# A change to a kernel

A Trainium2 kernel in raw Bass. Each change is traced through the code before it is run; then its result is given, and at the end why.

## The inputs

The reference program's inputs, by name, type and shape:

~~~text
x: float32 [8, 512, 256]
ctx_1024: float32 [8, 1024, 256]
mask_1x1xSxS2_bk1: bool [1, 1, 512, 1024]
L0_xattn_w_q: float32 [256, 1024]
L0_xattn_w_k: float32 [256, 1024]
L0_xattn_w_v: float32 [256, 1024]
L0_xattn_w_o: float32 [1024, 256]
L0_ffn_kernel: float32 [256, 256]
L0_ffn_bias: float32 [256]
L0_ffn_a: float32 [256, 16]
L0_ffn_b: float32 [16, 256]
~~~

## The kernel

This version passes the check below. Parts that the changes do not touch are left out, as marked.

~~~python
import concourse.bass as bass
from concourse import mybir
from contextlib import ExitStack
fp32 = mybir.dt.float32
fp16 = mybir.dt.float16
i32 = mybir.dt.int32
u8 = mybir.dt.uint8
ALU = mybir.AluOpType
ACT = mybir.ActivationFunctionType
AX = mybir.AxisListType
P = 128
EPS = 1e-5
QMAX = 7.0
ROUND = 1.5 * 2.0 ** 23
LOWEST = -3.0e38
MASKED = -1.0e30
WINDOW = 160
REST = WINDOW - P
GROUP = P // REST
WS = 64.0
def xattn_ffn(nc, x, ctx_in, mask, w_q, w_k, w_v, w_o, kern, bias, lora_a, lora_b, out):
    B, S, D = x.shape
    K = ctx_in.shape[1]
    HD = w_q.shape[1]
    DH = 64
    H = HD // DH
    R = lora_a.shape[1]
    ST, KT, DT, HT = S // P, K // P, D // P, HD // P
    NG = H // GROUP
    SCALE = DH ** -0.5
    F_EXP = SCALE / (WS * WS)
# ... lines 32 to 39 left out
    with es:
        def sb(name, shape, dt=fp32):
            return es.enter_context(nc.sbuf_tensor(name, shape, dt))
        def sem(name):
            return es.enter_context(nc.semaphore(name))
        ident = sb("ident", [P, P])
# ... lines 46 to 56 left out
        mask_u8 = sb("mask_u8", [P, ST, K], u8)[:, :, :]
        flag = sb("flag", [P, 1], i32)
        span = sb("span", [P, 20])
        batch_row = sb("batch_row", [P, B, 2])
        key_rows = sb("key_rows", [P, B, 2], i32)
        wait_slot = sb("wait_slot", [P, 1])
        ARENA = 186 * 1024
        arena = sb("arena", [P, ARENA // 4])
        class Layout:
            def __init__(self):
                self.at = 0
            def take(self, shape, dt=fp32):
                n = 1
                for s in shape:
                    n *= s
                words = n if dt in (fp32, i32) else n // 2
                a = arena[:, self.at:self.at + words]
                self.at += words
                assert self.at * 4 <= ARENA, self.at * 4
                if dt != fp32:
                    a = a.bitcast(dt)
                names = [f"a{i}" for i in range(len(shape))]
                if len(shape) == 1:
                    return a
                return a.rearrange(f"p ({' '.join(names)}) -> p {' '.join(names)}",
                                   **{m: s for m, s in zip(names[1:], shape[1:])})
# ... lines 83 to 119 left out
        f_ffn_hi = f.take([DT, D], fp16)
        f_ffn_lo = f.take([DT, D], fp16)
        c_all = f.take([B, 2, D])
        c_in = f.take([2, D])
        x_in = f.take([ST, D])
        xn = f.take([ST, D])
        xT_hi = f.take([DT, S], fp16)
        xT_lo = f.take([DT, S], fp16)
        cT_hi = f.take([DT, 2, WINDOW], fp16)
        cT_lo = f.take([DT, 2, WINDOW], fp16)
        k_pair = f.take([HT, 2, WINDOW], fp16)
        q_pair_hi = f.take([HT, S], fp16)
        q_pair_lo = f.take([HT, S], fp16)
        f_k = [f.take([H, 2, WINDOW], fp16) for _ in range(2)]
# ... lines 134 to 154 left out
        x1 = f.take([D])
# ... lines 156 to 170 left out
        KEEP, REST_KEEP = 11, 12
        ps_a = es.enter_context(nc.psum_tensor("ps_a", [P, 2, 1024], fp32))
        gp_s = ps_a
        ps_b = [es.enter_context(nc.psum_tensor(f"ps_b{i}", [P, 512], fp32)) for i in range(4)]
# ... lines 175 to 232 left out
        gathered = [sem(f"gathered{i}") for i in range(2)]
        c_loaded = sem("c_loaded")
        f_chain = sem("f_chain")
        ln_var_made = sem("ln_var_made")
        ln_rstd_made = sem("ln_rstd_made")
        xn_made = sem("xn_made")
        item_made = sem("item_made")
        item_hi = sem("item_hi")
        item_done = sem("item_done")
        k_moved = sem("k_moved")
        q_moved = [sem(f"q_moved{i}") for i in range(NG)]
        scored = sem("scored")
        max_made = sem("max_made")
        exp_made = sem("exp_made")
        turned = sem("turned")
# ... lines 248 to 259 left out
        ITEMS = []
# ... lines 261 to 273 left out
        NI = len(ITEMS)
        assert NI % 2 == 0
        NU = ST * H
        TAIL = 5
        def item_evacuation(eng, kind, i, j, src, copy, scale_copy):
            if kind == "xT":
                return copy(g_xT[:, i, :], src[:, :])
            if kind == "cT":
                return copy(g_cT[:, i, j * 512:(j + 1) * 512], src[:, :])
            if kind == "q":
                return scale_copy(g_qT[:, i, :], src[:, :])
            if kind == "k":
                return copy(g_kT[:, i, j * 512:(j + 1) * 512], src[:, :])
            n = 512 // DH
            return copy(g_v[:, i, j * n:(j + 1) * n, 0:DH], src[:, :].rearrange("p (h d) -> p h d", h=n))
        NS = ST * NG
        NT = B * ST
        LAST = B * NS
        SLOTS = LAST + 2 * NG
        LANES = 3
        PROJ = [["c", "x0"], ["x1"], ["k0", "k1"], ["k2"],
                ["k3", "v0"], ["v1"], ["r0", "r1"], [],
                ["q0"], ["q1"], ["q2", "q3"], [],
                ["q4", "q5"], ["q6"], ["q7"], []]
        LATE = [[("o0", 1)], [("n", 2), ("o1", 1)], [("f", 2)], [("w", 1)]]
        K_TILES = 2
        ALL_PROJ = [i for slot in PROJ for i in slot]
        AHEAD = "q5"
        SPLIT = ("o0", "o1", "n")
        LOOP_AT, LOOP_END = 2 * NG, 2 * NG + 2 * NS * ((B - 2) // 2)
        def slot_items(k):
            proj = PROJ[k % NS] if k < LAST - NS else []
            late = [(name, k // NG - back) for name, back in LATE[k % NG] if 0 <= k // NG - back < NT]
            return proj, late
        def items_before(k):
            n = hi = len(ALL_PROJ)
            for j in range(k):
                proj, late = slot_items(j)
                n, hi = n + len(proj) + len(late), hi + len(proj) + sum(name in SPLIT for name, _ in late)
            return n, hi
        PAIR_ITEMS, PAIR_HI = [items_before(LOOP_AT + 2 * NS)[i] - items_before(LOOP_AT)[i] for i in range(2)]
        assert all(sum(map(len, slot_items(k))) <= LANES for k in range(SLOTS))
        assert PAIR_ITEMS % LANES == 0
        class Slot:
            def __init__(self, k, turn=None):
                self.k, self.turn = k, turn
                self.u, self.batch, self.par = k % NS, k // NS, k // NS % 2
                self.t, self.g = self.u // NG, self.u % NG
                self.proj, self.late = slot_items(k)
                self.norm_ahead = k < LAST - 2 * NS
            def before(self):
                return Slot(self.k - 1, self.turn)
            def bank(self, i):
                return (items_before(self.k)[0] + i) % LANES
            def per_pair(self, n, first):
                return first if self.turn is None else self.turn * n + first
            def slots(self, each, more=0):
                return self.per_pair(2 * NS * each, self.k * each + more)
            def batches(self, each, more):
                return self.per_pair(2 * each, self.batch * each + more)
            def tiles(self, tile, each, more):
                return self.per_pair(2 * ST * each, tile * each + more)
            def item(self, i, more=0):
                return self.per_pair(PAIR_ITEMS, items_before(self.k)[0] + i + more)
            def hi_item(self, i, more=0):
                return self.per_pair(PAIR_HI, items_before(self.k)[1] + i + more)
        def all_slots(eng, run):
            for k in range(SLOTS):
                run(Slot(k))
        class Start(Slot):
            def __init__(self):
                self.k, self.turn, self.batch, self.par, self.proj = -1, None, -1, 1, ALL_PROJ
            def item(self, i, more=0):
                return i + more
            hi_item = item
            def bank(self, i):
                return i % LANES
        W_ORDER = (1, 2, 0, 3)
        def split_low(eng, i):
            eng.wait_ge(scaled, W_ORDER.index(i) + 1)
            eng.tensor_tensor(w_lo[i], raw_w[i], w_hi[i], ALU.subtract).then_inc(split_lo[i], 1)
        def ffn_max(pool):
            pool.wait_ge(ffn_max_part, 1)
            nc.gpsimd.partition_all_reduce(ffn_scale[:, 1:2], ffn_scale[:, 0:1], P,
                                           bass.bass_isa.ReduceOp.max).then_inc(ffn_max_all, 1)
        def ffn_weights(dve):
            steps = [0]
            def link(ins):
                steps[0] += 1
                ins.then_inc(ffn_steps, 1)
                dve.wait_ge(ffn_steps, steps[0])
# ... lines 365 to 376 left out
        def fast_sp(sp):
            def move_keys(s, done):
                sp.wait_ge(item_done, done)
                dst = f_k[1 - s.par].rearrange("p (m e) i k -> p m e (i k)", e=2)
                src = k_pair.rearrange("p m i k -> p m (i k)")
                for half in range(2):
                    for e in range(2):
                        sp.dma_start(dst[half * DH:(half + 1) * DH, :, e, :],
                                     src[e * DH:(e + 1) * DH, :, :]).then_inc(k_moved, 16)
            def move_queries(s, done, grp):
                sp.wait_ge(item_done, done)
                dst = f_q[1 - s.par].rearrange("p (m e) q -> p m e q", e=2)
                m = slice(GROUP // 2 * grp, GROUP // 2 * (grp + 1))
                for e in range(2):
                    own, other = slice(e * DH, (e + 1) * DH), slice((1 - e) * DH, (2 - e) * DH)
                    sp.dma_start(dst[own, m, e, :], q_pair_hi[own, m, :]).then_inc(q_moved[grp], 16)
                    sp.dma_start(dst[other, m, e, :], q_pair_lo[own, m, :]).then_inc(q_moved[grp], 16)
            s = Start()
            sp.wait_ge(xn_made, ST)
            sp.dma_start(x_in, x_v[1]).then_inc(x_loaded, 16)
            move_keys(s, ALL_PROJ.index("k3") + 1)
            sp.wait_ge(gathered[1], 16 * 2 * (B - 1))
            sp.dma_start(c_in, c_all[:, 1]).then_inc(c_loaded, 16)
            for grp in range(NG):
                move_queries(s, ALL_PROJ.index(f"q{GROUP // 2 * (grp + 1) - 1}") + 1, grp)
            def slot(s):
                if "k3" in s.proj:
                    move_keys(s, s.item(len(s.proj)))
                if s.u == 8 and s.norm_ahead:
                    sp.wait_ge(xn_made, s.batches(ST, 2 * ST))
                    sp.dma_start(x_in, x_v[s.per_pair(2, s.batch + 2)]).then_inc(x_loaded, 16)
                    sp.dma_start(c_in, c_all[:, s.per_pair(2, s.batch + 2)]).then_inc(c_loaded, 16)
                for grp in range(NG):
                    if f"q{GROUP // 2 * (grp + 1) - 1}" in s.proj:
                        move_queries(s, s.item(len(s.proj)), grp)
                tile = s.k // NG
                if s.g == 2 and s.k < LAST:
                    if tile >= 2:
                        sp.wait_ge(t_var_made, s.tiles(tile, 1, -1))
                    sp.dma_start(x_res[:, tile % 2], xt_v[s.tiles(tile, 1, 0)]).then_inc(res_loaded[tile % 2], 16)
                if s.g == 3 and tile >= 2:
                    sp.wait_ge(out_made, s.tiles(tile, 1, -1))
                    sp.dma_start(outt_v[s.tiles(tile, 1, -2)], y[:, tile % 2]).then_inc(out_stored[tile % 2], 16)
            all_slots(sp, slot)
            for i in range(2):
                sp.wait_ge(out_stored[i], 16 * (B * ST // 2 + 1))
        def fast_pool(pool):
            for b in range(B):
                for j in range(2):
                    nc.gpsimd.indirect_dma_start(
                        out=c_in[:, j, :] if b == 0 else c_all[:, b, j, :], out_offset=None, in_=ctx_rows,
                        in_offset=bass.IndirectOffsetOnAxis(ap=key_rows[:, b, j:j + 1], axis=0)) \
                        .then_inc(gathered[min(b, 1)], 16)
            def norm(n):
                pool.wait_ge(ln_var_made, n)
                nc.gpsimd.tensor_tensor(ln_rstd, ln_var, neg_half[:, :], ALU.pow).then_inc(ln_rstd_made, 1)
            split_low(nc.gpsimd, 3)
            norm(2)
            def slot(s):
                if s.g == 0 and s.k >= 2 * NG:
                    tile = s.k // NG - 2
                    pool.wait_ge(t_var_made, s.tiles(tile, 1, 1))
                    nc.gpsimd.tensor_tensor(t_rstd, t_var, neg_half[:, 0:1], ALU.pow).then_inc(t_rstd_made, 1)
                    nc.gpsimd.tensor_tensor(x1b, x1, bias_all[:, :], ALU.add).then_inc(x1b_made, 1)
                if s.u == 11 and s.norm_ahead:
                    norm(s.batches(1, 3))
            all_slots(pool, slot)
        def fast_act(act):
            def item(s, i, name):
                par = 1 - s.par
                kind, j = name[0], int(name[1:] or 0)
                act.wait_ge(item_made, s.item(i, 1))
                bank = p_item[s.bank(i)]
                if kind == "c":
                    src = bank[:, :].rearrange("p (d t k) -> p d t k", d=DT, t=2)
                    nc.scalar.activation(cT_hi[:, :, :, 0:P], src, ACT.Copy)
                    ins = nc.scalar.activation(cT_hi[:, :, 0, P:WINDOW], src[:, :, 1, 0:P:GROUP], ACT.Copy)
                elif kind == "x":
                    ins = nc.scalar.activation(xT_hi[:, j, :], bank[:, :], ACT.Copy)
                elif kind == "k":
                    a, z = K_TILES * j, K_TILES * (j + 1)
                    if j == 0 and s.k >= 0:
                        act.wait_ge(k_moved, s.batches(64, 64))
                    ins = nc.scalar.activation(
                        k_pair[:, a:z, 0, :],
                        bank[:, 0:(z - a) * WINDOW].rearrange("p (m k) -> p m k", m=z - a), ACT.Copy)
                elif kind == "v":
                    n = H // 2
                    ins = nc.scalar.activation(v_hi[par][:, n * j:n * (j + 1), 0:DH],
                                               bank[:, :].rearrange("p (h d) -> p h d", h=n), ACT.Copy,
                                               scale=span[:, KEEP:KEEP + 1])
                elif kind == "r":
                    src = bank[:, :].rearrange("p (g e d) -> p g e d", e=GROUP, d=DH)
                    for e in range(GROUP):
                        ins = nc.scalar.activation(vr_hi[par][:, 2 * j:2 * j + 2, e, 0:DH], src[:, :, e, :],
                                                   ACT.Copy, scale=span[:, REST_KEEP + e:REST_KEEP + e + 1])
                else:
                    if j % 2 == 0 and s.k >= 0:
                        act.wait_ge(q_moved[j // 2], s.batches(64, 64))
                    ins = nc.scalar.activation(q_pair_hi[:, j, :], bank[:, :], ACT.Copy)
                ins.then_inc(item_hi, 1)
            def exps(s):
                act.wait_ge(max_made, s.slots(1, 2))
                for h in range(GROUP):
                    ins = nc.scalar.activation(probs[(s.k + 1) % 2][:, :, h],
                                               p_scores[:, h // 2, h % 2 * WINDOW:(h % 2 + 1) * WINDOW], ACT.Exp,
                                               bias=neg_max[:, 1, h:h + 1], scale=F_EXP)
                ins.then_inc(exp_made, 1)
            def tail_item(s, i, name):
                act.wait_ge(item_made, s.item(i, 1))
                bank = p_item[s.bank(i)]
                if name == "n":
                    ins = nc.scalar.activation(x2T_hi.rearrange("p t q -> p (t q)"), bank[:, 0:D], ACT.Copy)
                else:
                    m = slice(HT // 2 * int(name[1]), HT // 2 * (int(name[1]) + 1))
                    ins = nc.scalar.activation(oT_hi[:, m, :].rearrange("p t q -> p (t q)"), bank[:, :], ACT.Copy)
                ins.then_inc(item_hi, 1)
            s = Start()
            for i, name in enumerate(ALL_PROJ):
                item(s, i, name)
                if name == "k3":
                    act.wait_ge(ffn_made, 1)
                    nc.scalar.activation(f_ffn_hi, ffn_w[:, :, :], ACT.Copy).then_inc(split_hi, 1)
                if name == AHEAD:
                    exps(s)
            def slot(s):
                if s.k < LAST:
                    act.wait_ge(turned, s.slots(1, 1))
                    nc.scalar.activation(pT_hi[s.k % 2].rearrange("p h q -> p (h q)"),
                                         p_trans[:, 0:(GROUP + 1) * P], ACT.Copy).then_inc(pT_hi_made, 1)
                if s.k < LAST - 1:
                    exps(s)
                for i, name in enumerate(s.proj):
                    item(s, i, name)
                for i, (name, _) in enumerate(s.late):
                    if name in SPLIT:
                        tail_item(s, len(s.proj) + i, name)
            all_slots(act, slot)
        def fast_dve(dve):
            links = [0]
            def link(s, ins):
                links[0] += 1
                ins.then_inc(f_chain, 1)
                dve.wait_ge(f_chain, s.per_pair(PAIR_LINKS, links[0]))
            PAIR_LINKS = 2 * (NS * 2 + 2 * ST + 2)
# ... lines 522 to 524 left out
            def norm_stats(s, t, n):
                dve.wait_ge(x_loaded, n)
                ins = nc.vector.bn_stats(ln_stats[:, t, :], x_in[:, t, :])
                if t == ST - 1:
                    link(s, ins)
            def norm_var(s):
                nc.vector.memset(wait_slot[:, :], 0.0)
                for t in range(ST):
                    ins = nc.vector.bn_aggr(ln_mv[:, t, :], ln_stats[:, t, :])
                link(s, ins)
                nc.vector.tensor_scalar(ln_var, ln_mv[:, :, 1], EPS, None, ALU.add).then_inc(ln_var_made, 1)
            def norm_apply(t, n):
                dve.wait_ge(ln_rstd_made, n)
                nc.vector.tensor_scalar(xn[:, t, :], x_in[:, t, :], ln_mv[:, t, 0:1], ln_rstd[:, t:t + 1],
                                        ALU.subtract, ALU.mult).then_inc(xn_made, 1)
            def item(s, i, name):
                par = 1 - s.par
                kind, j = name[0], int(name[1:] or 0)
                dve.wait_ge(item_hi, s.hi_item(i, 1))
                bank = p_item[s.bank(i)]
                if kind == "c":
                    src = bank[:, :].rearrange("p (d t k) -> p d t k", d=DT, t=2)
                    nc.vector.tensor_tensor(cT_lo[:, :, :, 0:P], src, cT_hi[:, :, :, 0:P], ALU.subtract)
                    ins = nc.vector.tensor_tensor(cT_lo[:, :, 0, P:WINDOW], src[:, :, 1, 0:P:GROUP],
                                                  cT_hi[:, :, 0, P:WINDOW], ALU.subtract)
                elif kind == "x":
                    ins = nc.vector.tensor_tensor(xT_lo[:, j, :], bank[:, :], xT_hi[:, j, :], ALU.subtract)
                elif kind == "k":
                    a, z = K_TILES * j, K_TILES * (j + 1)
                    ins = nc.vector.tensor_tensor(
                        k_pair[:, a:z, 1, :],
                        bank[:, 0:(z - a) * WINDOW].rearrange("p (m k) -> p m k", m=z - a),
                        k_pair[:, a:z, 0, :], ALU.subtract)
                elif kind == "v":
                    n = H // 2
                    ins = nc.vector.scalar_tensor_tensor(
                        out=v_lo[par][:, n * j:n * (j + 1), 0:DH], in0=bank[:, :].rearrange("p (h d) -> p h d", h=n),
                        scalar=span[:, KEEP:KEEP + 1], in1=v_hi[par][:, n * j:n * (j + 1), 0:DH], op0=ALU.mult,
                        op1=ALU.subtract)
                elif kind == "r":
                    src = bank[:, :].rearrange("p (g e d) -> p g e d", e=GROUP, d=DH)
                    for e in range(GROUP):
                        ins = nc.vector.scalar_tensor_tensor(
                            out=vr_lo[par][:, 2 * j:2 * j + 2, e, 0:DH], in0=src[:, :, e, :],
                            scalar=span[:, REST_KEEP + e:REST_KEEP + e + 1],
                            in1=vr_hi[par][:, 2 * j:2 * j + 2, e, 0:DH], op0=ALU.mult, op1=ALU.subtract)
                else:
                    ins = nc.vector.tensor_tensor(q_pair_lo[:, j, :], bank[:, :], q_pair_hi[:, j, :], ALU.subtract)
                ins.then_inc(item_done, 1)
            def maxima(s):
                dve.wait_ge(scored, s.slots(1, 2))
                link(s, nc.vector.tensor_reduce(
                    neg_max[:, 0, :].rearrange("p (i e) -> p i e", i=2),
                    p_scores[:, :, 0:2 * WINDOW].rearrange("p i (e k) -> p i e k", e=2), AX.X, ALU.max, negate=True))
                nc.vector.tensor_scalar(neg_max[:, 1, :], neg_max[:, 0, :], F_EXP, None, ALU.mult) \
                    .then_inc(max_made, 1)
            split_low(nc.vector, 1)
            for i, name in enumerate(ALL_PROJ):
                item(start, i, name)
                if name == "k3":
                    ffn_weights(dve)
                    dve.wait_ge(split_hi, 5)
                    nc.vector.tensor_tensor(f_ffn_lo, ffn_w[:, :, :], f_ffn_hi, ALU.subtract).then_inc(ffn_split, 1)
                if name == "v1":
                    for t in range(ST):
                        norm_stats(start, t, 32)
                    norm_var(start)
                if name == "q1":
                    for t in range(ST):
                        norm_apply(t, 2)
                if name == "q2":
                    for par in range(2):
                        nc.vector.memset(v_lo[par][:, :, DH], 0.0)
                        nc.vector.memset(vr_lo[par][:, :, :, DH], 0.0)
                        nc.vector.tensor_scalar(v_hi[par][:, :, DH], ones_h[:, 0:H], span[:, KEEP:KEEP + 1], None, ALU.mult)
                        for e in range(GROUP):
# ... lines 601 to 605 left out
            def tail_item(s, i, name, tile):
                bank = p_item[s.bank(i)]
                if name in SPLIT:
                    split_before = sum(other in SPLIT for other, _ in s.late[:i - len(s.proj)])
                    dve.wait_ge(item_hi, s.hi_item(len(s.proj) + split_before, 1))
                else:
                    dve.wait_ge(item_made, s.item(i, 1))
                if name[0] == "o":
                    m = slice(HT // 2 * int(name[1]), HT // 2 * (int(name[1]) + 1))
                    nc.vector.tensor_tensor(oT_lo[:, m, :].rearrange("p t q -> p (t q)"), bank[:, :],
                                            oT_hi[:, m, :].rearrange("p t q -> p (t q)"), ALU.subtract) \
                        .then_inc(item_done, 1)
                elif name == "n":
                    nc.vector.tensor_tensor(x2T_lo.rearrange("p t q -> p (t q)"), bank[:, 0:D],
                                            x2T_hi.rearrange("p t q -> p (t q)"), ALU.subtract).then_inc(item_done, 1)
                elif name == "w":
                    dve.wait_ge(res_loaded[tile % 2], s.per_pair(16 * ST, 16 * (tile // 2 + 1)))
                    nc.vector.scalar_tensor_tensor(out=x1, in0=bank[:, 0:D], scalar=1.0 / (WS * WS),
                                                   in1=x_res[:, tile % 2], op0=ALU.mult, op1=ALU.add) \
                        .then_inc(item_done, 1)
                    dve.wait_ge(item_done, s.item(i, 1))
                    link(s, nc.vector.bn_stats(t_stats, x1))
                    nc.vector.memset(wait_slot[:, :], 0.0)
                    link(s, nc.vector.bn_aggr(t_mv, t_stats))
                    nc.vector.tensor_scalar(t_var, t_mv[:, 1:2], EPS, None, ALU.add).then_inc(t_var_made, 1)
                else:
                    dve.wait_ge(x1b_made, s.tiles(tile, 1, 1))
# ... lines 633 to 636 left out
            def slot(s):
                for name, tile in s.late:
                    if name == "n":
                        dve.wait_ge(t_rstd_made, s.tiles(tile, 1, 1))
                        nc.vector.tensor_scalar(x2, x1, t_mv[:, 0:1], t_rstd, ALU.subtract, ALU.mult) \
                            .then_inc(x2_made, 1)
                if 2 <= s.k <= LAST + 1:
                    k = s.k - 2
                    out_bank = p_out[:, 0:GROUP * (DH + 1)].rearrange("p (h d) -> p h d", h=GROUP)
                    dve.wait_ge(pv_made, s.slots(1, -1))
                    link(s, nc.vector.reciprocal(inv_sum[k % 2], out_bank[:, :, DH]))
                    nc.vector.tensor_tensor(
                        attn[k // NG % 2][:, k % NG * GROUP * DH:(k % NG + 1) * GROUP * DH]
                        .rearrange("p (h d) -> p h d", h=GROUP),
                        out_bank[:, :, 0:DH], inv_sum[k % 2].unsqueeze(2).broadcast_to([P, GROUP, DH]), ALU.mult) \
                        .then_inc(attn_made, 1)
                b = s.before()
                first = 1
                if s.k >= 1:
                    for i, name in enumerate(b.proj[:first]):
                        item(b, i, name)
                if s.k < LAST - 1:
                    maxima(s)
                if s.k >= 1:
                    for i, name in enumerate(b.proj[first:]):
                        item(b, first + i, name)
                    for i, (name, tile) in enumerate(b.late):
                        tail_item(b, len(b.proj) + i, name, tile)
                if s.k < LAST:
                    dve.wait_ge(pT_hi_made, s.slots(1, 1))
                    nc.vector.tensor_tensor(pT_lo[s.k % 2].rearrange("p h q -> p (h q)"),
                                            p_trans[:, 0:(GROUP + 1) * P],
                                            pT_hi[s.k % 2].rearrange("p h q -> p (h q)"), ALU.subtract) \
                        .then_inc(pT_lo_made, 1)
                if s.norm_ahead and s.u in (9, 10):
                    for t in range(ST // 2 * (s.u - 9), ST // 2 * (s.u - 8)):
                        norm_stats(s, t, s.batches(16, 16 * 3))
                if s.norm_ahead and s.u == 11:
                    norm_var(s)
                if s.norm_ahead and s.u >= NS - ST:
                    norm_apply(s.u - (NS - ST), s.batches(1, 3))
            all_slots(dve, slot)
        def fast_pe(pe):
            def wt(i, half):
                return (w_hi, w_lo)[half][i].rearrange("p (t n) -> p t n", t=HT if i == 3 else DT)
            def halves(dst, terms, first=True, last=True):
                n = 3 * len(terms)
                for j, (a_hi, a_lo, b_hi, b_lo) in enumerate(terms):
                    for i, (a, c) in enumerate(((a_hi, b_hi), (a_hi, b_lo), (a_lo, b_hi))):
                        at = 3 * j + i
                        mm = nc.tensor.matmul(dst, a, c, start=(first and at == 0), stop=(last and at == n - 1))
                return mm
            def claim(s, i):
                if s.k >= 0 or i >= LANES:
                    pe.wait_ge(item_done, s.item(i, 1 - LANES))
                return p_item[s.bank(i)]
            def item(s, i, name):
                kind, j = name[0], int(name[1:] or 0)
                bank = claim(s, i)
                if kind == "c":
                    if s.k < 0:
                        pe.wait_ge(gathered[0], 16 * 2)
                    else:
                        pe.wait_ge(c_loaded, s.batches(16, 16))
                    for d in range(DT):
                        for part in range(2):
                            mm = nc.tensor.transpose(bank[:, (2 * d + part) * P:(2 * d + part + 1) * P],
                                                     c_in[:, part, d * P:(d + 1) * P], ident[:, :])
                elif kind == "x":
                    pe.wait_ge(xn_made, s.batches(ST, 2 * ST))
                    for t in range(ST):
                        mm = nc.tensor.transpose(bank[:, t * P:(t + 1) * P], xn[:, t, j * P:(j + 1) * P], ident[:, :])
                elif kind == "k":
                    a, z = K_TILES * j, K_TILES * (j + 1)
                    for m in range(a, z):
                        cols = slice(m * P, (m + 1) * P)
                        mm = halves(bank[:, (m - a) * WINDOW:(m - a + 1) * WINDOW],
                                    [(wt(1, 0)[:, d, cols], wt(1, 1)[:, d, cols], cT_hi[:, d, 0, :],
                                      cT_lo[:, d, 0, :]) for d in range(DT)])
                elif kind == "q":
                    cols = slice(j * P, (j + 1) * P)
                    mm = halves(bank[:, :], [(wt(0, 0)[:, d, cols], wt(0, 1)[:, d, cols], xT_hi[:, d, :],
                                              xT_lo[:, d, :]) for d in range(DT)])
                else:
                    part = 0 if kind == "v" else 1
                    cols = slice(j * 512, (j + 1) * 512)
                    mm = halves(bank[:, :], [(cT_hi[:, d, part, 0:P], cT_lo[:, d, part, 0:P], wt(2, 0)[:, d, cols],
                                              wt(2, 1)[:, d, cols]) for d in range(DT)])
                mm.then_inc(item_made, 1)
            def scores(s):
                k = s.k + 1
                par, t, grp = k // NS % 2, k % NS // NG, k % NG
                if t == 0:
                    pe.wait_ge(q_moved[grp], s.per_pair(128, 64 * (k // NS + 1)))
                    if grp == 0:
                        pe.wait_ge(k_moved, s.per_pair(128, 64 * (k // NS + 1)))
                for i in range(2):
                    for e in range(2):
                        h = grp * GROUP + 2 * i + e
                        for half in range(2):
                            mm = nc.tensor.matmul(p_scores[:, i, e * WINDOW:(e + 1) * WINDOW],
                                                  f_q[par][:, h, t * P:(t + 1) * P], f_k[par][:, h, half, :],
                                                  start=(half == 0), stop=(half == 1))
                mm.then_inc(scored, 1)
            start = Start()
            for i, name in enumerate(ALL_PROJ):
                if name in ("k0", "v0", "q0"):
                    pe.wait_ge(split_lo[{"k0": 1, "v0": 2, "q0": 0}[name]], 1)
                item(start, i, name)
                if name == AHEAD:
                    scores(start)
            pe.wait_ge(keep_made, 1)
            pe.wait_ge(split_lo[3], 1)
            pe.wait_ge(ffn_split, 1)
            def tail_item(s, i, name, tile):
                bank = claim(s, i)
                if name[0] == "o":
                    pe.wait_ge(attn_made, s.slots(1, -2 if name == "o0" else -1))
                    for m in range(HT // 2):
                        c = int(name[1]) * HT // 2 + m
                        mm = nc.tensor.transpose(bank[:, m * P:(m + 1) * P],
                                                 attn[tile % 2][:, c * P:(c + 1) * P], ident[:, :])
                elif name == "w":
                    between = slot_items(s.k - 1)
                    pe.wait_ge(item_done, s.item(0, -len(between[0] + between[1])))
                    mm = halves(bank[:, 0:D], [(oT_hi[:, m, :], oT_lo[:, m, :], wt(3, 0)[:, m, :],
                                                wt(3, 1)[:, m, :]) for m in range(HT)])
# ... lines 764 to 767 left out
                else:
                    after = len(slot_items(s.k - 1)[1]) - 1
                    pe.wait_ge(item_done, s.item(0, -after))
                    mm = halves(bank[:, 0:D], [(x2T_hi[:, d, :], x2T_lo[:, d, :], f_ffn_hi[:, d, :],
                                                f_ffn_lo[:, d, :]) for d in range(DT)])
                mm.then_inc(item_made, 1)
            def slot(s):
                if s.k < LAST:
                    pe.wait_ge(exp_made, s.slots(1, 1))
                if s.k < LAST - 1:
                    scores(s)
                if s.k < LAST:
                    if s.k >= 1:
                        pe.wait_ge(pT_lo_made, s.slots(1, 0))
                    pr = probs[s.k % 2]
                    for h in range(GROUP):
                        nc.tensor.transpose(p_trans[:, h * P:(h + 1) * P], pr[:, 0:P, h], ident[:, :])
                    nc.tensor.transpose(p_trans[:, GROUP * P:(GROUP + 1) * P],
                                        pr[:, P:WINDOW, :].rearrange("p k e -> p (k e)"), ident[:, :]) \
                        .then_inc(turned, 1)
                if 1 <= s.k <= LAST:
                    k = s.k - 1
                    par, grp = k // NS % 2, k % NG
                    hi, lo, dst = pT_hi[k % 2], pT_lo[k % 2], p_out
                    cols = DH + 1
                    if s.k == LAST:
                        pe.wait_ge(pT_lo_made, LAST)
                    if s.k >= 2:
                        pe.wait_ge(attn_made, s.slots(1, -1))
                    halves(dst[:, 0:GROUP * cols],
                           [(hi[:, GROUP, :], lo[:, GROUP, :], vr_hi[par][:, grp].rearrange("p e d -> p (e d)"),
                             vr_lo[par][:, grp].rearrange("p e d -> p (e d)"))], last=False)
                    for e in range(GROUP):
                        h = grp * GROUP + e
                        mm = halves(dst[:, e * cols:(e + 1) * cols],
                                    [(hi[:, e, :], lo[:, e, :], v_hi[par][:, h, :], v_lo[par][:, h, :])],
                                    first=False, last=(e == GROUP - 1))
                    mm.then_inc(pv_made, 1)
                for i, name in enumerate(s.proj):
                    item(s, i, name)
                for i, (name, tile) in enumerate(s.late):
                    tail_item(s, len(s.proj) + i, name, tile)
            all_slots(pe, slot)
        def after_setup(eng):
            for i in range(4):
                eng.wait_ge(raw_loaded[i], 16)
            eng.wait_ge(scaled, 4)
            eng.wait_ge(split_lo[0], 1)
            eng.wait_ge(split_lo[2], 1)
            eng.wait_ge(ffn_made, 1)
            eng.wait_ge(xn_made, ST)
        def general_sp(sp):
            after_setup(sp)
# ... lines 821 to 829 left out
            for i in range(2):
                sp.wait_ge(y_stored[i], 16 * (B * ST // 2 + 1))
        def general_pool(pool):
            after_setup(pool)
            nc.gpsimd.memset(g_v[:, :, :, DH:DH + 1], 1.0).then_inc(g_ones, 1)
            with pool.Fori(0, B) as b:
                pool.wait_ge(g_var, b * (ST + 1) + 1)
                nc.gpsimd.tensor_tensor(rstd[:, :], var_eps[:, :], neg_half[:, :], ALU.pow).then_inc(g_rstd, 1)
                for t in range(ST):
                    pool.wait_ge(g_var, b * (ST + 1) + (t + 2))
                    nc.gpsimd.tensor_tensor(rstd[:, 0:1], var_eps[:, 0:1], neg_half[:, 0:1],
                                            ALU.pow).then_inc(g_rstd, 1)
                    pool.wait_ge(g_x1_made, b * ST + (t + 1))
                    nc.gpsimd.tensor_tensor(g_x1b[:, :], g_x1[:, :], bias_all[:, :], ALU.add).then_inc(g_x1b_made, 1)
        def general_act(act):
            after_setup(act)
            act.sem_inc(y_stored[0], 16)
            act.sem_inc(y_stored[1], 16)
            with act.Fori(0, B) as b:
# ... lines 849 to 855 left out
                for u in range(NU):
# ... lines 857 to 860 left out
                    nc.scalar.activation(g_pT[:, KT // 2:KT, :].rearrange("p t q -> p (t q)"), gp_t[1][:, :],
                                         ACT.Copy).then_inc(g_pT_act, 1)
        def general_dve(dve):
            ffn_weights(dve)
# ... lines 865 to 867 left out
            dve.wait_ge(g_setup, 1)
            nc.vector.tensor_scalar(g_mask, g_mask, MASKED, None, ALU.mult).then_inc(g_setup, 1)
            dve.wait_ge(g_setup, 2)
            nc.vector.tensor_reduce(g_nan, g_mask, AX.X, ALU.max).then_inc(g_setup, 1)
# ... lines 872 to 874 left out
            LINKS = ST + 1 + NU + ST * 2
            with dve.Fori(0, B) as b:
                chain[0] = 0
                base = b * LINKS
                def link(ins, apart=False):
                    chain[0] += 1
                    ins.then_inc(g_dve, 1)
                    dve.wait_ge(g_dve, base + chain[0])
                    if apart:
                        nc.vector.memset(wait_slot[:, :], 0.0)
# ... lines 885 to 890 left out
                link(ins)
                nc.vector.tensor_scalar(var_eps[:, :], mean_var[:, :, 1], EPS, None, ALU.add).then_inc(g_var, 1)
                dve.wait_ge(g_rstd, b * (ST + 1) + 1)
                for t in range(ST):
# ... lines 895 to 902 left out
                def mask_scores(u):
                    t = u // H
                    dve.wait_ge(g_scores, b * NU + (u + 1))
                    dve.wait_ge(g_probs, b * NU + (u + 1))
                    nc.vector.memset(wait_slot[:, :], 0.0)
                    link(nc.vector.tensor_tensor_reduce(
                        out=g_s[:, :], in0=gp_s[:, u % 2, :], in1=g_mask[:, t, :], scale=1.0, scalar=LOWEST,
                        op0=ALU.add, op1=ALU.max, accum_out=g_max[:, 0:1]))
                    nc.vector.tensor_scalar(g_max[:, 1:2], g_max[:, 0:1], -1.0, None, ALU.mult).then_inc(g_masked, 1)
                def norm_heads(u):
                    h = u % H
                    dve.wait_ge(g_pv, b * NU + (u + 1))
                    dve.wait_ge(g_o_made, b * NU + (u + 1))
                    nc.vector.reciprocal(g_inv[:, :], gp_o[:, DH:DH + 1]).then_inc(g_inv_made, 1)
                    dve.wait_ge(g_inv_made, b * NU + (u + 1))
                    nc.vector.tensor_scalar(g_o[:, h * DH:(h + 1) * DH], gp_o[:, 0:DH], g_inv[:, :],
                                            g_nan[:, u // H:u // H + 1], ALU.mult, ALU.add).then_inc(g_o_made, 1)
# ... lines 920 to 997 left out
                def scores(u):
                    t, h = u // H, u % H
                    lo = DH * (h % 2)
                    for c in range(K // 512):
                        mm = nc.tensor.matmul(gp_s[:, u % 2, c * 512:(c + 1) * 512],
                                              g_qT[lo:lo + DH, h // 2, t * P:(t + 1) * P],
                                              g_kT[lo:lo + DH, h // 2, c * 512:(c + 1) * 512], start=True, stop=True)
                    mm.then_inc(g_scores, 1)
# ... lines 1006 to 1052 left out
        def path(eng, fast, general):
            eng.wait_ge(setup_done, 1)
            with eng.If(eng.value_load(flag[0:1, 0:1], min_val=0, max_val=1)):
                fast(eng)
            with eng.Else():
                general(eng)
        @block.sync
        def _(sp):
            sp.dma_start(mask_u8[:, :, :], mask_v).then_inc(mask_loaded, 16)
            sp.dma_start(x_in, x_v[0]).then_inc(x_loaded, 16)
            for i in W_ORDER:
                sp.dma_start(raw_w[i].rearrange("p (t n) -> p t n", t=HT if i == 3 else DT),
                             (w_q, w_k, w_v, w_o)[i].rearrange("(t p) n -> p t n", p=P)).then_inc(raw_loaded[i], 16)
            path(sp, fast_sp, general_sp)
# ... lines 1067 to 1108 left out
            def link(ins):
                steps[0] += 1
                ins.then_inc(setup_dve, 1)
                dve.wait_ge(setup_dve, steps[0])
# ... lines 1113 to 1127 left out
            def col(i):
                return span[:, i:i + 1]
# ... lines 1130 to 1196 left out
_INS = ['x', 'ctx_1024', 'mask_1x1xSxS2_bk1', 'L0_xattn_w_q', 'L0_xattn_w_k', 'L0_xattn_w_v', 'L0_xattn_w_o',
        'L0_ffn_kernel', 'L0_ffn_bias', 'L0_ffn_a', 'L0_ffn_b']
_OUTS = [((8, 512, 256), 'float32')]
def kernel(**inputs):
# ... lines 1201 to 1206 left out
    for name in _INS:
        a = _np.ascontiguousarray(inputs[name])
        arrays[f"in_{name}_dram"] = a
        args.append(nc.dram_tensor(f"in_{name}_dram", a.shape, _mybir.dt.from_np(a.dtype), kind="ExternalInput").ap())
    for i, (shape, dtype) in enumerate(_OUTS):
        dt = _mybir.dt.from_np(_np.dtype(dtype))
        args.append(nc.dram_tensor(f"out_{i}_dram", shape, dt, kind="ExternalOutput").ap())
# ... lines 1214 to 1218 left out
~~~

## The check

Each version is built for the chip and then run in the instruction-level simulator with its race detector on. The run must end, and the outputs must be finite and agree with the reference within bounds. A version can fail by a data race, a semaphore race, a deadlock, NaN or inf, wrong values, a read of memory that it has not written, or a refusal by the build. The simulator fills memory that was never written with NaN and refuses most reads of bytes that still belong to an earlier tile.

## Change 1, to the kernel above

~~~diff
--- before.py
+++ after.py
@@ -60,7 +60,7 @@
         batch_row = sb("batch_row", [P, B, 2])
         key_rows = sb("key_rows", [P, B, 2], i32)
         wait_slot = sb("wait_slot", [P, 1])
-        ARENA = 186 * 1024
+        ARENA = 190 * 1024
         arena = sb("arena", [P, ARENA // 4])
         class Layout:
             def __init__(self):
@@ -123,8 +123,8 @@
         c_in = f.take([2, D])
         x_in = f.take([ST, D])
         xn = f.take([ST, D])
-        xT_hi = f.take([DT, S], fp16)
-        xT_lo = f.take([DT, S], fp16)
+        x_split = f.take([2, ST * D], fp16)
+        xT = f.take([2, ST, DT, P], fp16)
         cT_hi = f.take([DT, 2, WINDOW], fp16)
         cT_lo = f.take([DT, 2, WINDOW], fp16)
         k_pair = f.take([HT, 2, WINDOW], fp16)
@@ -236,6 +236,9 @@
         ln_var_made = sem("ln_var_made")
         ln_rstd_made = sem("ln_rstd_made")
         xn_made = sem("xn_made")
+        xn_hi = sem("xn_hi")
+        xn_split = sem("xn_split")
+        xT_loaded = sem("xT_loaded")
         item_made = sem("item_made")
         item_hi = sem("item_hi")
         item_done = sem("item_done")
@@ -291,7 +294,7 @@
         LAST = B * NS
         SLOTS = LAST + 2 * NG
         LANES = 3
-        PROJ = [["c", "x0"], ["x1"], ["k0", "k1"], ["k2"],
+        PROJ = [["c"], [], ["k0", "k1"], ["k2"],
                 ["k3", "v0"], ["v1"], ["r0", "r1"], [],
                 ["q0"], ["q1"], ["q2", "q3"], [],
                 ["q4", "q5"], ["q6"], ["q7"], []]
@@ -313,7 +316,6 @@
             return n, hi
         PAIR_ITEMS, PAIR_HI = [items_before(LOOP_AT + 2 * NS)[i] - items_before(LOOP_AT)[i] for i in range(2)]
         assert all(sum(map(len, slot_items(k))) <= LANES for k in range(SLOTS))
-        assert PAIR_ITEMS % LANES == 0
         class Slot:
             def __init__(self, k, turn=None):
                 self.k, self.turn = k, turn
@@ -391,15 +393,25 @@
                     own, other = slice(e * DH, (e + 1) * DH), slice((1 - e) * DH, (2 - e) * DH)
                     sp.dma_start(dst[own, m, e, :], q_pair_hi[own, m, :]).then_inc(q_moved[grp], 16)
                     sp.dma_start(dst[other, m, e, :], q_pair_lo[own, m, :]).then_inc(q_moved[grp], 16)
+            def turn_queries(split, used):
+                sp.wait_ge(xn_split, split)
+                if used is not None:
+                    sp.wait_ge(item_made, used)
+                sp.dma_start_transpose(xT.rearrange("p i t d q -> p (i t d) q"),
+                                       x_split.rearrange("p i n -> p (i n)")).then_inc(xT_loaded, 16)
             s = Start()
             sp.wait_ge(xn_made, ST)
             sp.dma_start(x_in, x_v[1]).then_inc(x_loaded, 16)
+            turn_queries(1, None)
             move_keys(s, ALL_PROJ.index("k3") + 1)
             sp.wait_ge(gathered[1], 16 * 2 * (B - 1))
             sp.dma_start(c_in, c_all[:, 1]).then_inc(c_loaded, 16)
             for grp in range(NG):
                 move_queries(s, ALL_PROJ.index(f"q{GROUP // 2 * (grp + 1) - 1}") + 1, grp)
             def slot(s):
+                if s.u == 0 and s.proj:
+                    last = s.before()
+                    turn_queries(s.batches(1, 2), s.item(0) if s.k else len(ALL_PROJ))
                 if "k3" in s.proj:
                     move_keys(s, s.item(len(s.proj)))
                 if s.u == 8 and s.norm_ahead:
@@ -421,7 +433,17 @@
             for i in range(2):
                 sp.wait_ge(out_stored[i], 16 * (B * ST // 2 + 1))
         def fast_pool(pool):
+            def split_queries(made, turned):
+                pool.wait_ge(xn_made, made)
+                if turned is not None:
+                    pool.wait_ge(xT_loaded, turned)
+                rows = xn.rearrange("p t d -> p (t d)")
+                nc.gpsimd.tensor_copy(x_split[:, 0, :], rows).then_inc(xn_hi, 1)
+                pool.wait_ge(xn_hi, made // ST if isinstance(made, int) else made)
+                nc.gpsimd.tensor_tensor(x_split[:, 1, :], rows, x_split[:, 0, :], ALU.subtract).then_inc(xn_split, 1)
             for b in range(B):
+                if b == 1:
+                    split_queries(ST, None)
                 for j in range(2):
                     nc.gpsimd.indirect_dma_start(
                         out=c_in[:, j, :] if b == 0 else c_all[:, b, j, :], out_offset=None, in_=ctx_rows,
@@ -432,6 +454,7 @@
                 nc.gpsimd.tensor_tensor(ln_rstd, ln_var, neg_half[:, :], ALU.pow).then_inc(ln_rstd_made, 1)
             split_low(nc.gpsimd, 3)
             norm(2)
+            split_queries(2 * ST, 16)
             def slot(s):
                 if s.g == 0 and s.k >= 2 * NG:
                     tile = s.k // NG - 2
@@ -440,6 +463,14 @@
                     nc.gpsimd.tensor_tensor(x1b, x1, bias_all[:, :], ALU.add).then_inc(x1b_made, 1)
                 if s.u == 11 and s.norm_ahead:
                     norm(s.batches(1, 3))
+                if s.u == NS - 1 and s.norm_ahead:
+                    split_next(s)
+            def split_next(s):
+                rows = xn.rearrange("p t d -> p (t d)")
+                pool.wait_ge(xn_made, s.batches(ST, 3 * ST))
+                nc.gpsimd.tensor_copy(x_split[:, 0, :], rows).then_inc(xn_hi, 1)
+                pool.wait_ge(xn_hi, s.batches(1, 3))
+                nc.gpsimd.tensor_tensor(x_split[:, 1, :], rows, x_split[:, 0, :], ALU.subtract).then_inc(xn_split, 1)
             all_slots(pool, slot)
         def fast_act(act):
             def item(s, i, name):
@@ -451,8 +482,6 @@
                     src = bank[:, :].rearrange("p (d t k) -> p d t k", d=DT, t=2)
                     nc.scalar.activation(cT_hi[:, :, :, 0:P], src, ACT.Copy)
                     ins = nc.scalar.activation(cT_hi[:, :, 0, P:WINDOW], src[:, :, 1, 0:P:GROUP], ACT.Copy)
-                elif kind == "x":
-                    ins = nc.scalar.activation(xT_hi[:, j, :], bank[:, :], ACT.Copy)
                 elif kind == "k":
                     a, z = K_TILES * j, K_TILES * (j + 1)
                     if j == 0 and s.k >= 0:
@@ -533,7 +562,9 @@
                     ins = nc.vector.bn_aggr(ln_mv[:, t, :], ln_stats[:, t, :])
                 link(s, ins)
                 nc.vector.tensor_scalar(ln_var, ln_mv[:, :, 1], EPS, None, ALU.add).then_inc(ln_var_made, 1)
-            def norm_apply(t, n):
+            def norm_apply(t, n, split):
+                if t == 0:
+                    dve.wait_ge(xn_split, split)
                 dve.wait_ge(ln_rstd_made, n)
                 nc.vector.tensor_scalar(xn[:, t, :], x_in[:, t, :], ln_mv[:, t, 0:1], ln_rstd[:, t:t + 1],
                                         ALU.subtract, ALU.mult).then_inc(xn_made, 1)
@@ -547,8 +578,6 @@
                     nc.vector.tensor_tensor(cT_lo[:, :, :, 0:P], src, cT_hi[:, :, :, 0:P], ALU.subtract)
                     ins = nc.vector.tensor_tensor(cT_lo[:, :, 0, P:WINDOW], src[:, :, 1, 0:P:GROUP],
                                                   cT_hi[:, :, 0, P:WINDOW], ALU.subtract)
-                elif kind == "x":
-                    ins = nc.vector.tensor_tensor(xT_lo[:, j, :], bank[:, :], xT_hi[:, j, :], ALU.subtract)
                 elif kind == "k":
                     a, z = K_TILES * j, K_TILES * (j + 1)
                     ins = nc.vector.tensor_tensor(
@@ -591,7 +620,7 @@
                     norm_var(start)
                 if name == "q1":
                     for t in range(ST):
-                        norm_apply(t, 2)
+                        norm_apply(t, 2, 1)
                 if name == "q2":
                     for par in range(2):
                         nc.vector.memset(v_lo[par][:, :, DH], 0.0)
@@ -674,7 +703,7 @@
                 if s.norm_ahead and s.u == 11:
                     norm_var(s)
                 if s.norm_ahead and s.u >= NS - ST:
-                    norm_apply(s.u - (NS - ST), s.batches(1, 3))
+                    norm_apply(s.u - (NS - ST), s.batches(1, 3), s.batches(1, 2))
             all_slots(dve, slot)
         def fast_pe(pe):
             def wt(i, half):
@@ -702,10 +731,6 @@
                         for part in range(2):
                             mm = nc.tensor.transpose(bank[:, (2 * d + part) * P:(2 * d + part + 1) * P],
                                                      c_in[:, part, d * P:(d + 1) * P], ident[:, :])
-                elif kind == "x":
-                    pe.wait_ge(xn_made, s.batches(ST, 2 * ST))
-                    for t in range(ST):
-                        mm = nc.tensor.transpose(bank[:, t * P:(t + 1) * P], xn[:, t, j * P:(j + 1) * P], ident[:, :])
                 elif kind == "k":
                     a, z = K_TILES * j, K_TILES * (j + 1)
                     for m in range(a, z):
@@ -715,8 +740,11 @@
                                       cT_lo[:, d, 0, :]) for d in range(DT)])
                 elif kind == "q":
                     cols = slice(j * P, (j + 1) * P)
-                    mm = halves(bank[:, :], [(wt(0, 0)[:, d, cols], wt(0, 1)[:, d, cols], xT_hi[:, d, :],
-                                              xT_lo[:, d, :]) for d in range(DT)])
+                    if j == 0:
+                        pe.wait_ge(xT_loaded, s.batches(16, 32))
+                    mm = halves(bank[:, :].rearrange("p (t q) -> p t q", t=ST),
+                                [(wt(0, 0)[:, d, cols], wt(0, 1)[:, d, cols], xT[:, 0, :, d, :],
+                                  xT[:, 1, :, d, :]) for d in range(DT)])
                 else:
                     part = 0 if kind == "v" else 1
                     cols = slice(j * 512, (j + 1) * 512)
@@ -742,6 +770,8 @@
             for i, name in enumerate(ALL_PROJ):
                 if name in ("k0", "v0", "q0"):
                     pe.wait_ge(split_lo[{"k0": 1, "v0": 2, "q0": 0}[name]], 1)
+                if name == "k0":
+                    pe.wait_ge(item_done, 1)
                 item(start, i, name)
                 if name == AHEAD:
                     scores(start)
~~~

### Trace

1. Hunks in order.
- `ARENA` goes from 186 to 190 KiB.
- `xT_hi`, `xT_lo` become `x_split` [2, 1024] and `xT` [2, 4, 2, 128], all fp16.
- New semaphores `xn_hi`, `xn_split`, `xT_loaded`.
- `PROJ` loses `x0`, `x1`; the assert on `PAIR_ITEMS % LANES` goes.
- SP gains `turn_queries`, called once at the start and at each `s.u == 0` whose `s.proj` is not empty.
- Pool gains `split_queries` (twice) and `split_next` (at `s.u == NS - 1`).
- ACT, DVE and PE lose kind "x".
- `norm_apply` gains a wait on `xn_split`.
- PE "q" reads `xT` after `xT_loaded`.
- PE start waits `item_done` 1 before `k0`.

2. Sizes. Output (8, 512, 256) gives B=8, S=512, D=256, so ST=4, DT=2. `q0`..`q7` give HT=8, H=16; GROUP=128//32=4, NG=4, NS=16, LAST=128, SLOTS=136. The old pair took 2·2·512·2 = 4096 bytes. The new pair takes 4096+4096. Growth is 4096 bytes, exactly the 4 KiB added to `ARENA`. The whole SBUF total cannot be formed, since lines 46 to 56 are left out.

3. Is the transposed layout right? The source column is i·1024 + t·256 + d·128 + p, so the 128-column block number is 8i + 2t + d. The destination `p (i t d) q` has the same block number. Hence `xT[p,i,t,d,q]` = `x_split[q,i,t*256+d*128+p]`, which is `xn[q,t,d*128+p]`. The matmul takes `xT[:, 0, :, d, :]`, 4×128 columns, into the bank viewed `p (t q)`. Column t·128+q is the old `xT_hi[:, d, :]` order. The contraction is over feature p in block d, matching `wt(0, 0)[:, d, cols]`. One bank holds 512 fp32, so the output fits.

4. Legality. The Trainium skill's DMA page asks for HWDGE issue, 2-byte data, an SBUF destination and a partition dim that is a multiple of 16. SP, fp16, SBUF and 128 satisfy these. It also warns of two transposing streams; SP is the only one printed. 32-byte alignment depends on left-out takes; the printed ones from `f_ffn_hi` to `xn` all have sizes that are multiples of 1024 bytes. The split on Pool touches SBUF only, not PSUM.

5. Banks and the removed assert. ALL_PROJ has 17 names, and each batch adds 20 tail items, so a pair has 74, and 74 % 3 = 2. Does a loop reuse banks by turn? `all_slots` runs `Slot(k)` with `turn=None`, so `per_pair` returns `first`, and `bank` is the absolute item number modulo 3. `claim` waits n-2 completions, that is, item n-3. ACT, DVE and PE all count from the same lists.

6. Which waits went with "x" items? In the old start, `k0` was item 3 and its claim gave `item_done` 1, so c was done. Now `k0` is item 1 and has no claim; the added `pe.wait_ge(item_done, 1)` supplies it.

7. The same question in slot 2, batch 0. Slot 0 has c (item 17); slot 1 has nothing, because `n` and `o1` need tiles -2 and -1. So `k0` is item 18 and claims `item_done` 16, whereas c needs 18. The claim does not order `cT`. Another route: PE slot 2 waits `exp_made` 3 first. ACT reaches that after `max_made` 3, from `maxima` of DVE slot 1. DVE slot 1 runs `item(b, i, name)` for c before that `maxima`, and DVE is strict FIFO. `maxima` also links, and the later `pT_lo_made` 2 comes after it too. The c subtraction itself waited `item_hi`, so `cT_hi` is covered. At slot 18, c, o0, n, o1 precede `k0` (base+4), claiming base+2, which covers c.

8. Start chain. DVE setup raises `xn_made` to 4. Pool copies hi, waits `xn_hi` 1, subtracts, raises `xn_split` to 1. SP waits that and transposes; `xT_loaded` 16. PE `q0` waits `s.batches(16, 32)` with batch -1, which is 16. `norm_apply` at q1 waits `xn_split` 1, so `xn` is not overwritten while Pool reads. Pool's `norm(2)` precedes its second split, so `ln_rstd_made` 2 arrives, `xn_made` becomes 8, and the second split passes both `xn_made` 8 and `xT_loaded` 16. No cycle: SP's first transpose needs only Pool's first split.

9. Second transpose, slot 0: `xn_split` 2 and `item_made` 17. The latter covers q7, the last reader of old `xT`; matmuls complete in program order. PE q0 in slot 8 waits 32. The two DMAs on `xT_loaded` never overlap, since q items of one round already waited for the first.

10. `split_next` has no `xT_loaded` wait. Can it overwrite `x_split` under the second DMA? At k=15 it waits `xn_made` 12, whose last increment is DVE `norm_apply` in slot 15. DVE handled item q0 in slot 9, which required ACT, and so `item_made` of q0, which PE issued after `xT_loaded` 32. The DMA had therefore finished. The chain repeats with batch+1: 48 at slot 24, `xn_made` 16 at slot 31.

11. Last trips. `norm_ahead` holds for k<96, batches 0 to 5, so `xn_split` ends at 8. `s.proj` at u=0 is non-empty up to k=96, batch 6, which waits 8. `xT_loaded` ends at 16·8=128, and q0 of batch 6 waits 96+32=128. `norm_apply` in batch 5 waits 7, available from batch 4. Counts meet.

12. Deadlock around the new SP wait. Slot 16 waits `items_before(16)` issued by PE. Those need keys moved in SP slot 4, queries moved in slot 9 and residual loads at g=2, all earlier on SP. Pool at u=15 needs DVE slot 15, which needs `t_rstd` and `x1b` from Pool slots at or before 12. No cycle appears.

13. Other readers. `c_in` reload at u=8 follows `move_keys` in slot 4, which waits through v0, after c. Tail `w` waits for everything before slot k-1, and `f` for all but `o1`; both are computed from the lists, so the shorter `PROJ` shifts them consistently. Pool's RAW on `x_split[:, 0, :]` is guarded by `xn_hi`, batch+3 = 3 at batch 0 after two earlier splits.

14. Weighing. The riskiest accesses are the `cT` read in slot 2, closed by PE's `exp_made` wait, and the unguarded `x_split` overwrite, closed by `xn_made` following q0. What remains open is the builder's acceptance of `dma_start_transpose` with a 16-block destination, and the unseen SBUF total. No printed line leads to a failure, so the forecast is a pass.

Verdict before the run: it passes the check (chance of passing: 75 in 100).

### Result

The version passed the check. It also gave the right result on a Trainium2 chip.

## Why change 1 passed

A near version read memory that it had not written, or went out of bounds:

~~~text
RuntimeError: Attempt to read data for sbuf tensor arena (id: 24) accessed memory that's uninitialized
~~~

From that version to this one:

~~~diff
--- before.py
+++ after.py
@@ -771,4 +771,6 @@
                 if name in ("k0", "v0", "q0"):
                     pe.wait_ge(split_lo[{"k0": 1, "v0": 2, "q0": 0}[name]], 1)
+                if name == "k0":
+                    pe.wait_ge(item_done, 1)
                 item(start, i, name)
                 if name == AHEAD:
~~~

The weak place is PE's first `k0`, which reads `cT_hi` and `cT_lo`. ACT and DVE write these only when they evacuate `c`. In the original start, `c`, `x0`, `x1` put `k0` at item 3. `claim` tests `i >= LANES`, so it waited `item_done` 3 + 1 - 3 = 1, and a bank-reuse wait also carried the data order.

With the x items gone, `k0` is item 1 and gets no claim wait. Its other wait, `split_lo[1]`, does not help: `split_low(nc.vector, 1)` runs before DVE's item loop. Only the added `pe.wait_ge(item_done, 1)` orders it. DVE raises that count with its last `c` subtraction, after waiting `item_hi` 1, so both halves are written.

The near version differs by exactly these two lines, and its run stopped on uninitialized bytes of `arena`, which holds `cT_hi` and `cT_lo`. The message names no instruction; the read is likely `k0`'s operand. The rule comes from the code: a `claim` wait orders only what its count reaches. In slot 2 `k0` is item 18 and claims just 16, but `exp_made` 3 comes through DVE's slot-1 `maxima`, placed after `c`.

The trace in hindsight. The forecast was right. Step 6 decided it: removing the x items took away the first `k0`'s only wait for `c`, and the added line restores it. Recounting gives 17 start items, 74 per pair, slot 2's claim of 16 against 18, `xn_split` ending at 8 and `xT_loaded` at 128, as the trace has them. Step 2's unformed SBUF total, and steps 4 and 14 on alignment and acceptance of `dma_start_transpose`, rested on left-out lines or the builder; the passing build and the right result on the chip settle them. Step 8's first `xn_made` of 4 also comes from setup lines left out.

To carry over. When items are removed from a list whose position decides a buffer-reuse wait, recount the first items that lose that wait and find what else orders their operands' writers before the read.
